# A change to a kernel

A Trainium2 kernel in raw Bass. Each change is traced through the code before it is run; then its result is given, and at the end why.

## The inputs

The reference program's inputs, by name, type and shape:

~~~text
x: float32 [8, 64, 1024]
ctx_2048: float32 [8, 1601, 1024]
mask_BxSx4224_bf0: bool [8, 64, 2112]
L0_xattn_wq: float32 [1024, 1024]
L0_xattn_wk: float32 [1024, 1024]
L0_xattn_wv: float32 [1024, 1024]
L0_xattn_wo: float32 [1024, 1024]
L0_attn_w_qkv: float32 [3072, 1024]
L0_attn_w_out: float32 [1024, 1024]
L0_ffn_Wg: float32 [8, 1024, 1024]
L0_ffn_Wu: float32 [8, 1024, 1024]
L0_ffn_Wd: float32 [8, 1024, 1024]
L0_ffn_Wr: float32 [1024, 8]
L0_ffn_temperature: float32 [1]
~~~

## The kernel

This version passes the check below. Parts that the changes do not touch are left out, as marked.

~~~python
import concourse.bass as bass
from concourse import mybir
from contextlib import ExitStack
F32 = mybir.dt.float32
F32R = mybir.dt.float32r
BF16 = mybir.dt.bfloat16
I32 = mybir.dt.int32
ALU = mybir.AluOpType
ACT = mybir.ActivationFunctionType
AX = mybir.AxisListType
P = 128
B, QL, D, KV = 8, 64, 1024, 1601
C = D // P
TOK = B * QL
TT = TOK // P
H, DH = 16, 64
NE, F = 8, 1024
HALF = 512
UNIT = 2048
RING = 4
AHEAD = RING - 1
KFULL = 3 * HALF
KREM = KV - KFULL
KTAIL = KREM + 1
KEYS = KV + QL
NCH = 14
EPS = 1e-5
U_Q, U_K, U_V = 0, 4, 8
U_KEYS0 = 12
PER_BATCH = 14
U_WO = U_KEYS0 + B * PER_BATCH
U_QKV = U_WO + 4
U_WOUT = U_QKV + 12
U_FFN = U_WOUT + 4
PER_EXPERT = 12
W_FFN = U_FFN - B * PER_BATCH
O_LN1 = 0
O_QK = O_LN1 + 8
O_V = O_QK + 16
O_WO = O_V + 8
O_LN2 = O_WO + 8
O_QKV = O_LN2 + 8
O_WOUT = O_QKV + 24
O_LN3 = O_WOUT + 8
O_FFN = O_LN3 + 8
CAP = 256
NT = CAP // P
ITEMS = 2 * NE
assert NT * P == CAP and 2 * CAP == TOK
ROPE = 3 * DH
LIST = 5
ROUTE = CAP + NE + NE * NE + 3 * TT
SCALE = 1.0 / 32.0
HEAD_SCALE = 0.125
CENTER = 0.36787944117144233
LOWER = 0.21231792754821915
UPPER = 0.5
def released():
    silent, table = 0, []
    def unit(sem, value):
        nonlocal silent
        if sem is None:
            silent += 1
            sem, value = "unit_used", silent
        table.append((sem, value))
    def projection(base, groups):
        for g in range(groups):
            unit(None, 0)
            unit("out_ready", base + 4 * (g + 1))
# ... lines 70 to 89 left out
class Steps:
    def __init__(self, engine, sem):
        self.engine, self.sem, self.n, self.k, self.i, self.per = engine, sem, 0, 0, 0, 0
    def done(self, ins):
        ins.then_inc(self.sem, 1)
        self.k += 1
    def wait(self):
        self.engine.wait_ge(self.sem, self.n + self.k + self.per * self.i)
    def loop(self, i, per):
        self.n, self.k, self.i, self.per = self.n + self.k, 0, i, per
    def end(self, turns):
        assert self.k == self.per, (self.k, self.per)
        self.n, self.k, self.i, self.per = self.n + self.per * turns, 0, 0, 0
def perceiver_block(nc, x_d, ctx_d, keys_d, tail_d, w_d, wr_d, temp_d, ident_d, rope_d, route_d, count_d, out_d):
    with ExitStack() as ctx:
        def sb(name, shape, dt=F32):
            return ctx.enter_context(nc.sbuf_tensor(name, shape, dt))
        def sem(name):
            return ctx.enter_context(nc.semaphore(name))
        new_k_d = nc.dram_tensor("new_keys_t", (P, C, TOK), F32).ap()
        x_mid_d = nc.dram_tensor("x_mid", (P, TT * D), F32).ap()
        new_v_d = nc.dram_tensor("new_values", (TOK, D), F32).ap()
        x_norm_d = nc.dram_tensor("x_norm", (TOK, D), F32).ap()
        ps = ctx.enter_context(nc.psum_tensor("ps", [P, 8, HALF], F32))
        raw = sb("raw", [P, RING, UNIT])
        hi = sb("hi", [P, RING, UNIT], F32R)
        lo = sb("lo", [P, RING, UNIT], F32R)
# ... lines 117 to 123 left out
        eps = sb("eps", [P, 1])
# ... lines 125 to 128 left out
        small = sb("small", [P, 15, TT * NE])
# ... lines 130 to 179 left out
        hpt_ready = sem("hpt_ready")
        hpt_evac = sem("hpt_evac")
        ho_ready = sem("ho_ready")
        ho_hi = sem("ho_hi")
        ho_split = sem("ho_split")
        wr_hi_done = sem("wr_hi_done")
        wr_split = sem("wr_split")
        logits_ready = sem("logits_ready")
        logits_out = sem("logits_out")
        logits_turned = sem("logits_turned")
        z_ready = sem("z_ready")
        ez_ready = sem("ez_ready")
        dist_ready = sem("dist_ready")
        edist_ready = sem("edist_ready")
        silu_done = sem("silu_done")
        rope_loaded = sem("rope_loaded")
        route_loaded = sem("route_loaded")
        count_loaded = sem("count_loaded")
        member_ready = sem("member_ready")
        rank_ready = sem("rank_ready")
        counts_ready = sem("counts_ready")
        routed = sem("routed")
        x_norm_stored = sem("x_norm_stored")
        sel_built = sem("sel_built")
        list_summed = sem("list_summed")
        list_ready = sem("list_ready")
        target_ready = sem("target_ready")
        gathered = [sem(f"gathered{n}") for n in range(NT)]
        rows_turned = sem("rows_turned")
        xg_hi = sem("xg_hi")
        xg_done = sem("xg_done")
        gu_ready = sem("gu_ready")
        h_split = sem("h_split")
        y_ready = sem("y_ready")
        y_done = sem("y_done")
        scattered = sem("scattered")
        pool_passed = sem("pool_passed")
        meta_ready = sem("meta_ready")
        with ExitStack() as phase:
            def pb(name, shape, dt=F32):
                return phase.enter_context(nc.sbuf_tensor(name, shape, dt))
            qs = pb("qs", [P, 2, C, P], F32R)
            pt = pb("pt", [P, NCH, P], F32R)
            S = pb("scores", [P, 2, KEYS])
            lorow = pb("lorow", [QL, 2, HALF])
            olo = pb("olo", [QL, D])
            O = pb("attended", [QL, D])
# ... lines 227 to 230 left out
            wr_raw = pb("wr_raw", [P, C, NE])
            temp = small[:, 14, 31:32]
        with ExitStack() as phase:
            qk = pb("qk", [P, TT, 2 * D])
            sc = pb("head_scores", [P, 2, D])
            qkt = pb("qkt", [P, 2 * C, P])
            pth = pb("pth", [P, H, QL])
            heads = pb("heads", [P, 3, H])
            rope_c = pb("rope_c", [P, ROPE])
            cos_t, sin_t, mask_t = (rope_c[:, j * DH:(j + 1) * DH] for j in range(3))
            hmx, hsum, hinv = (heads[:, j, :] for j in range(3))
            rope_a, rope_b = sc[:, 0, :].rearrange("p (s n) -> p s n", s=2), sc[:, 1, :].rearrange("p (s n) -> p s n", s=2)
            xn2 = sc[:, :, :]
        with ExitStack() as phase:
            with ExitStack() as early:
                def eb(name, shape, dt=F32):
                    return early.enter_context(nc.sbuf_tensor(name, shape, dt))
                rows = eb("rows", [P, NT, D])
                y = eb("y", [P, NT, D])
                sel = eb("sel", [P, TT, CAP], BF16)
                token_w = eb("token_w", [P, TT, ITEMS, LIST], BF16)
                item_list = eb("item_list", [P, TT, LIST], BF16)
                listed = eb("listed", [P, NT, LIST])
                slot_token = eb("slot_token", [P, NT])
                slot_w = eb("slot_w", [P, NT])
                source = eb("source", [P, NT], I32)
                target = eb("target", [P, 2, NT], I32)
                target_w = eb("target_w", [P, NT])
            pb("qk_space", [P, TT, 2 * D])
            h_hi = pb("h_hi", [P, C, CAP], F32R)
            h_lo = pb("h_lo", [P, C, CAP], F32R)
            count_c = pb("count_c", [P, 2 * P])
            earlier, ones = count_c[:, 0:P], count_c[:, P:2 * P]
            route_c = pb("route_c", [P, ROUTE])
            places = route_c[:, 0:CAP]
            expert_ids = route_c[:, CAP:CAP + NE]
            earlier_expert = route_c[:, CAP + NE:CAP + NE + NE * NE]
            token_id, token_p, token_t = (route_c[:, CAP + NE + NE * NE + j * TT:CAP + NE + NE * NE + (j + 1) * TT]
                                          for j in range(3))
        logits_t = xq[0:NE, TT * D:TT * D + TOK]
        silu = xq[:, TT * D:TT * D + 2 * CAP].rearrange("p (s n) -> p s n", s=2)
        xg = act_hi
        def xn_rows(n, t):
            if n == 2 and t >= 2:
                return qkt[:, :, :].rearrange("p (s c) n -> p s (c n)", s=2)[:, t - 2, :]
            return (xn1 if n == 0 else xn2)[:, t % 2, :]
        v = x
        free = released()
        release = {"gu_ready": gu_ready, "y_ready": y_ready, "out_ready": out_ready, "unit_used": unit_used,
                   "s_ready": s_ready, "o_ready": o_ready}
        assert len(free) == U_FFN + NE * PER_EXPERT
        block = ctx.enter_context(nc.Block())
        @block.sync
        def _(sp):
            def load(k, src, per=0, i=0, dst=None):
                if k >= RING:
                    sp.wait_ge(lo_done, k - RING + 1 + per * i)
                sp.dma_start(raw[:, k % RING, :] if dst is None else dst, src).then_inc(landed[k % RING], 16)
            def load_keys(k, b, per=0, i=0, first=False):
                for u in range(6):
                    load(k + u, keys_d[b, u], per, i)
                view = raw[:, (k + 6) % RING, 0:C * (KTAIL + QL)].rearrange("p (c n) -> p c n", c=C)
                load(k + 6, tail_d[b], per, i, view[:, :, 0:KTAIL])
                if first:
                    for s in range(2):
                        sp.wait_ge(kv_stored[s], 16 * 8)
                sp.dma_start(view[:, :, KTAIL:], new_k_d[:, :, bass.ds(b * QL, QL)]).then_inc(new_landed, 16)
            def load_values(k, b, per=0, i=0):
                for u in range(6):
                    load(k + u, ctx_d[b, 2 * P * u:2 * P * (u + 1), :].rearrange("(j p) d -> p j d", p=P), per, i,
                         raw[:, (k + u) % RING, :].rearrange("p (j d) -> p j d", j=2))
                load(k + 6, ctx_d[b, KFULL:KV, :], per, i, raw[0:KREM, (k + 6) % RING, 0:D])
                sp.dma_start(raw[0:QL, (k + 6) % RING, D:2 * D],
                             new_v_d[bass.ds(b * QL, QL), :]).then_inc(new_landed, 16)
# ... lines 305 to 336 left out
        def _(pool):
# ... lines 338 to 358 left out
            for t in range(TT):
                pool.wait_ge(xn_ready, 2 * TT + t + 1)
                pool.dma_start(x_norm_d[t * P:(t + 1) * P, :], xn_rows(2, t)).then_inc(x_norm_stored, 16)
            pool.dma_start(out_d.rearrange("(t p) d -> p t d", p=P), x[:, :, :]).then_inc(scattered, 16)
            def gather(e):
                pool.wait_ge(list_ready, e + 1)
                pool.sem_inc(pool_passed, 1)
                pool.wait_ge(x_norm_stored, 16 * TT)
                for n in range(NT):
                    pool.indirect_dma_start(rows[:, n, :], None, x_norm_d,
                                            bass.IndirectOffsetOnAxis(ap=source[:, n:n + 1], axis=0))\
                        .then_inc(gathered[n], 16)
            def scatter(e):
                for g in range(2):
                    for n in range(NT):
                        pool.wait_ge(y_done, 4 * e + (2 * g + n + 2))
                        pool.sem_inc(pool_passed, 1)
                        pool.wait_ge(scattered, 16)
                        pool.indirect_dma_start(out_d.rearrange("t (g d) -> (t g) d", g=2),
                                                bass.IndirectOffsetOnAxis(ap=target[:, g, n:n + 1], axis=0),
                                                y[:, n, g * HALF:(g + 1) * HALF], None, compute_op=ALU.add)\
                            .then_inc(scattered, 16)
            gather(0)
            for e in range(NE):
                if e + 1 < NE:
                    gather(e + 1)
                scatter(e)
            pool.wait_ge(scattered, 64 * NE + 16)
            pool.wait_ge(meta_ready, 1)
            more = pool.value_load(meta[0:1, 0:1], min_val=0, max_val=NE)
            with pool.If(more > 0):
                with pool.Fori(0, more) as j:
                    gather(j + NE)
                    scatter(j + NE)
                    pool.wait_ge(scattered, 64 * j + (64 * (NE + 1) + 16))
        TURN_BANK = 2
        LIST_BANK = 5
        Y_BANK = (6, 2)
        LN_BANK = (4, 0, 4)
        KEY_LAST, VALUE_LAST = "keys", "values"
        def part(buf, k, kind):
            if kind == KEY_LAST:
                return buf[:, k % RING, 0:C * (KTAIL + QL)]
            if kind == VALUE_LAST:
                return buf[0:KREM, k % RING, :]
            return buf[:, k % RING, :]
        def kind_of(pos):
            return {6: KEY_LAST, 13: VALUE_LAST}.get(pos % PER_BATCH)
        @block.scalar
        def _(act):
            def split(k, per=0, i=0, kind=None, used=None):
                act.wait_ge(landed[k % RING], 16 * (per // RING) * i + 16 * (k // RING + 1))
                if kind:
                    b2 = (k - U_KEYS0 - 6) // 7
                    act.wait_ge(new_landed, 16 * (b2 + 1) + 16 * (per // 7) * i)
                if used:
                    act.wait_ge(*used)
                elif k >= RING:
                    name, value = free[k - RING + per]
                    grows = free[k - RING + 2 * per][1] - value
                    act.wait_ge(release[name], grows * i + (value - grows) if per else value)
                act.activation(part(hi, k, kind), part(raw, k, kind), ACT.Copy).then_inc(hi_done, 1)
            def norm(n, base, after=lambda t: None):
                for t in range(TT):
                    act.wait_ge(stats_ready, TT * n + t + 1)
                    act.activation(std[:, t:t + 1], mv[:, t, 1:2], ACT.Sqrt, bias=eps[:, 0:1]).then_inc(std_ready, 1)
                for j in range(2 * TT):
                    t, h = j // 2, j % 2
                    act.wait_ge(out_ready, base + j + 1)
                    act.activation(act_hi[:, 4 * h:4 * h + 4, t * P:(t + 1) * P],
                                   ps[:, LN_BANK[n] + j % 4, :].rearrange("p (c n) -> p c n", c=4),
                                   ACT.Copy).then_inc(ln_hi, 1)
                    if h:
                        after(t)
            def first_units(t):
                if t > 0:
                    split(t - 1)
            act.wait_ge(eps_set, 1)
            norm(0, O_LN1, first_units)
            act.wait_ge(router_loaded, 16)
            act.activation(wr_hi[:, :, :], wr_raw[:, :, :], ACT.Copy).then_inc(wr_hi_done, 1)
            for k in range(U_Q, U_KEYS0):
                split(k + AHEAD)
            def q_hi(s, b, i=0):
                if s >= 2:
                    act.wait_ge(s_ready, 4 * (s - 1) + 8 * i)
                act.activation(qs[:, s % 2, :, 0:QL], q[:, b, :, :], ACT.Copy).then_inc(q_hi_done, 1)
            def score_rows(s, j, i=0):
                n = 4 * s + j
                w = HALF if j < 3 else KTAIL + QL
                act.wait_ge(s_ready, n + 1 + 8 * i)
                if n >= 2:
                    act.wait_ge(s_evac, n - 1 + 8 * i)
                act.activation(lorow[:, j % 2, 0:w], ps[QL:P, j, 0:w], ACT.Copy).then_inc(lorow_ready, 1)
            def exps(s, i=0):
                act.wait_ge(negmax_ready, s + 1 + 2 * i)
                act.activation(S[0:QL, s % 2, :], S[0:QL, s % 2, :], ACT.Exp, bias=nb[:, s % 2:s % 2 + 1], scale=SCALE,
                               accum_out=sums[:, s % 2:s % 2 + 1]).then_inc(p_ready, 1)
            def ot_hi(s, b, i=0):
                act.wait_ge(ot_ready, s + 1 + 2 * i)
                act.activation(act_hi[:, :, bass.ds(b * QL, QL)], ps[:, 6, :].rearrange("p (c n) -> p c n", c=C),
                               ACT.Copy).then_inc(ot_hi_done, 1)
            def step(s, i=0, loop=False, nxt=True):
                per = 2 * PER_BATCH if loop else 0
                k0 = U_KEYS0 + 7 + PER_BATCH * s
                for pos in range(0 if nxt else 7, PER_BATCH):
# ... lines 465 to 475 left out
                    if pos == (4 if nxt else 7):
                        if not nxt:
                            ot_hi(s - 1, s - 1)
                        for h, (a, e) in enumerate(((0, 8), (8, NCH))):
                            act.wait_ge(pt_ready, 2 * s + h + 1 + 4 * i)
                            act.activation(pt[:, a:e, 0:QL],
                                           ps[:, 4 + h, 0:(e - a) * QL].rearrange("p (k n) -> p k n", n=QL),
                                           ACT.Copy).then_inc(pt_hi_done, 1)
                    if pos == 10 and nxt:
                        exps(s + 1, i)
                    if pos == 8 and nxt:
                        q_hi(s + 2, 2 * i + (s + 2), i)
                    if pos == 13:
                        act.wait_ge(o_ready, s + 1 + 2 * i)
                        act.activation(olo[:, :], ps[QL:P, 6:8, :].rearrange("p a n -> p (a n)"),
                                       ACT.Copy).then_inc(olo_ready, 1)
                if not nxt:
                    split(k + AHEAD)
# ... lines 494 to 502 left out
            with act.Fori(0, 3) as i:
                step(1, i, True)
                step(2, i, True)
            step(7, nxt=False)
            ot_hi(7, 7)
            for k in range(U_WO, U_QKV):
# ... lines 509 to 513 left out
            def heads_t(t):
                for w in range(2):
                    act.wait_ge(tq_ready, 2 * t + w + 1)
                    act.activation(qkt[:, C * w:C * (w + 1), :].rearrange("p c n -> p (c n)"),
                                   ps[:, 2 * w:2 * w + 2, :].rearrange("p a n -> p (a n)"),
                                   ACT.Copy).then_inc(tq_evac, 1)
            def heads_exp(t):
                act.wait_ge(hs_shifted, t + 1)
                act.activation(sc[:, t % 2, :], sc[:, t % 2, :], ACT.Exp).then_inc(hs_exp, 1)
            act.activation(small[:, 14, 30:31], eps[:, :], ACT.Exp)
            heads_t(0)
            heads_t(1)
            heads_exp(0)
            for t in range(TT):
                act.wait_ge(hpt_ready, t + 1)
                for a in range(2):
                    for b in range(2):
                        heads_a = pth[b * QL:(b + 1) * QL, :, :].rearrange("p (m a) n -> p m a n", a=2)[:, :, a, :]
                        act.activation(heads_a, ps[a * QL:(a + 1) * QL, 0:2, :].rearrange("p k (j n) -> p (k j) n", n=P)
                                       [:, :, b * QL:(b + 1) * QL], ACT.Copy).then_inc(hpt_evac, 1)
                if t + 1 < TT:
                    heads_exp(t + 1)
                act.wait_ge(ho_ready, t + 1)
                act.activation(act_hi[:, :, t * P:(t + 1) * P].rearrange("p c (b n) -> p b c n", b=2),
                               ps[:, 6:8, :].rearrange("p b (c n) -> p b c n", c=C), ACT.Copy).then_inc(ho_hi, 1)
                if t + 2 < TT:
                    heads_t(t + 2)
            for k in range(U_WOUT, U_FFN):
                split(k + AHEAD)
            norm(2, O_LN3)
            act.activation(small[:, 14, 29:30], eps[:, :], ACT.Exp).then_inc(y_done, 1)
            act.wait_ge(logits_ready, 1)
            act.activation(logits_t, ps[0:NE, 0, 0:TOK], ACT.Copy).then_inc(logits_out, 1)
            act.wait_ge(z_ready, 1)
            act.activation(small[:, 1, :], small[:, 0, :], ACT.Exp, scale=-1.0).then_inc(ez_ready, 1)
            act.wait_ge(dist_ready, 1)
            act.activation(small[:, 5, :], small[:, 4, :], ACT.Exp, scale=-1.0 / 0.1).then_inc(edist_ready, 1)
            act.activation(small[:, 6, :], small[:, 4, :], ACT.Exp, scale=-1.0 / 0.3).then_inc(edist_ready, 1)
            def turned_hi(e):
                for b in range(4):
                    act.wait_ge(rows_turned, 4 * e + (b + 1))
                    act.activation(xg[:, 2 * b:2 * b + 2, 0:CAP],
                                   ps[:, TURN_BANK + b, :].rearrange("p (c n) -> p c n", c=2),
                                   ACT.Copy).then_inc(xg_hi, 1)
            def item(e, u0, first, more):
                if first:
                    for k in range(AHEAD):
                        split(u0 + k, PER_EXPERT, e)
                    turned_hi(e)
                for k in range(PER_EXPERT):
                    if more or k + AHEAD < PER_EXPERT:
                        split(u0 + k + AHEAD, PER_EXPERT, e, used=(gu_ready, 8 * e + 1) if k == 0 else None)
                    if k < 8:
                        act.wait_ge(gu_ready, 8 * e + (k + 1))
                        act.activation(silu[:, k % 2, :], ps[:, k % 2, 0:CAP], ACT.Silu).then_inc(silu_done, 1)
                    if k == 7 and more:
                        turned_hi(e + 1)
                    if k in (9, 11):
                        g = (k - 9) // 2
                        act.wait_ge(target_ready, e + 1)
                        for n in range(NT):
                            act.wait_ge(y_ready, 4 * e + (2 * g + n + 1))
                            act.activation(y[:, n, g * HALF:(g + 1) * HALF], ps[:, Y_BANK[g] + n, :], ACT.Copy,
                                           scale=target_w[:, n:n + 1]).then_inc(y_done, 1)
            turned_hi(0)
            with act.Fori(0, NE - 1) as e:
                item(e, U_FFN, False, True)
            item(NE - 1, U_FFN, False, False)
            act.wait_ge(meta_ready, 1)
            more = act.value_load(meta[0:1, 0:1], min_val=0, max_val=NE)
            with act.If(more > 0):
                with act.Fori(0, more) as j:
                    item(j + NE, U_FFN, True, False)
        @block.vector
        def _(dve):
            steps = Steps(dve, dve_step)
            def split(k, per=0, i=0, kind=None):
                dve.wait_ge(hi_done, k + 1 + per * i)
                dve.tensor_tensor(part(lo, k, kind), part(raw, k, kind), part(hi, k, kind),
                                  ALU.subtract).then_inc(lo_done, 1)
            def norm(n, base, rows, after=lambda t: None):
                def normalise(t):
                    dve.wait_ge(std_ready, TT * n + t + 1)
                    steps.done(dve.reciprocal(rstd[:, t:t + 1], std[:, t:t + 1]))
                    steps.wait()
                    if t >= 2 and n < 2:
                        dve.wait_ge(out_ready, base + 2 * (t - 2) + 2)
                    dve.tensor_scalar(xn_rows(n, t), x[:, t, :], mv[:, t, 0:1], rstd[:, t:t + 1],
                                      ALU.subtract, ALU.mult).then_inc(xn_ready, 1)
                def transposed_lo(t):
                    for h in range(2):
                        j = 2 * t + h
                        to = (slice(None), slice(4 * h, 4 * h + 4), slice(t * P, (t + 1) * P))
                        dve.wait_ge(ln_hi, 2 * TT * n + j + 1)
                        dve.tensor_tensor(act_lo[to], ps[:, LN_BANK[n] + j % 4, :].rearrange("p (c n) -> p c n", c=4),
                                          act_hi[to], ALU.subtract).then_inc(evacuated, 1)
                for t in range(TT):
                    rows(t)
                    for h in range(2):
                        steps.done(dve.bn_stats(stats[:, t, h, :], x[:, t, h * HALF:(h + 1) * HALF]))
                    steps.wait()
                    dve.bn_aggr(mv[:, t, :], stats[:, t, :, :].rearrange("p h n -> p (h n)")).then_inc(stats_ready, 1)
                    if t in (1, 2) or (n == 2 and t == 3):
                        normalise(t - 1)
                if n == 2:
                    normalise(3)
                for t in range(TT):
                    transposed_lo(t)
                    if n < 2 and t < 2:
                        normalise(2 + t)
                    after(t)
            dve.memset(eps[:, :], EPS).then_inc(eps_set, 1)
            def first_units(t):
                if t > 0:
                    split(t - 1)
# ... lines 629 to 654 left out
            def q_lo(s, b, i=0):
                dve.wait_ge(q_hi_done, s + 1 + 2 * i)
                dve.tensor_tensor(qs[:, s % 2, :, QL:P], q[:, b, :, :], qs[:, s % 2, :, 0:QL],
                                  ALU.subtract).then_inc(q_split, 1)
            def score_add(s, j, i=0):
                n = 4 * s + j
                w = HALF if j < 3 else KTAIL + QL
                at = j * HALF if j < 3 else KFULL - 1
                dve.wait_ge(lorow_ready, n + 1 + 8 * i)
                if j == 3:
                    dve.wait_ge(s_evac, n + 8 * i)
                dve.tensor_tensor(S[0:QL, s % 2, at:at + w], ps[0:QL, j, 0:w], lorow[:, j % 2, 0:w],
                                  ALU.add).then_inc(s_evac, 1)
            def row_max(s, i=0):
                dve.wait_ge(s_evac, 4 * s + 4 + 8 * i)
                steps.done(dve.tensor_reduce(mx[:, s % 2:s % 2 + 1], S[0:QL, s % 2, :], AX.X, ALU.max))
                steps.wait()
                dve.tensor_scalar(nb[:, s % 2:s % 2 + 1], mx[:, s % 2:s % 2 + 1], -SCALE, None,
                                  ALU.mult).then_inc(negmax_ready, 1)
            def ot_lo(s, b, i=0):
                dve.wait_ge(ot_hi_done, s + 1 + 2 * i)
                dve.tensor_tensor(act_lo[:, :, bass.ds(b * QL, QL)], ps[:, 6, :].rearrange("p (c n) -> p c n", c=C),
                                  act_hi[:, :, bass.ds(b * QL, QL)], ALU.subtract).then_inc(ot_split, 1)
            def step(s, i=0, loop=False, nxt=True):
                per = 2 * PER_BATCH if loop else 0
                k0 = U_KEYS0 + 7 + PER_BATCH * s
                for pos in range(0 if nxt else 7, PER_BATCH):
# ... lines 682 to 704 left out
                    if pos == 13:
                        dve.wait_ge(olo_ready, s + 1 + 2 * i)
                        dve.tensor_tensor(O[:, :], ps[0:QL, 6:8, :].rearrange("p a n -> p (a n)"), olo[:, :],
                                          ALU.add).then_inc(o_evac, 1)
                        steps.done(dve.reciprocal(rinv[:, s % 2:s % 2 + 1], sums[:, s % 2:s % 2 + 1]))
                        dve.wait_ge(o_evac, s + 1 + 2 * i)
# ... lines 711 to 732 left out
            def residual(u0, base, first_bank, n, ln_base):
                def add(g, t):
                    dve.wait_ge(out_ready, base + g * TT + t + 1)
                    to = x[:, t, g * HALF:(g + 1) * HALF]
                    dve.tensor_tensor(to, ps[:, (first_bank + 4 * g) % 8 + t, :], to, ALU.add).then_inc(evacuated, 1)
                def rows(t):
                    add(1, t)
                    dve.wait_ge(evacuated, base + TT + t + 1)
# ... lines 741 to 752 left out
            def rope(g, t, i):
# ... lines 754 to 765 left out
                steps.wait()
                dve.tensor_tensor(qk[:, t, bass.ds(i * D + g * HALF, HALF)], a, b, ALU.add).then_inc(evacuated, 1)
            with dve.Fori(0, 2) as i:
                steps.loop(i, 24)
# ... lines 770 to 784 left out
            def heads_scores(t):
                dve.wait_ge(hs_ready, t + 1)
                s3 = sc[:, t % 2, :].rearrange("p (h n) -> p h n", n=DH)
                dve.scalar_tensor_tensor(out=s3, in0=ps[:, 4:6, :].rearrange("p a (c n) -> p (a c) n", n=DH),
                                         scalar=HEAD_SCALE, in1=mask_t.unsqueeze(1).to_broadcast([P, H, DH]),
                                         op0=ALU.mult, op1=ALU.add).then_inc(hs_used, 1)
                dve.wait_ge(hs_used, t + 1)
                steps.done(dve.tensor_reduce(hmx, s3, AX.X, ALU.max))
                steps.wait()
                dve.tensor_tensor(s3, s3, hmx.unsqueeze(2).to_broadcast([P, H, DH]),
                                  ALU.subtract).then_inc(hs_shifted, 1)
            def heads_norm(t):
                s3 = sc[:, t % 2, :].rearrange("p (h n) -> p h n", n=DH)
                dve.wait_ge(hs_exp, t + 1)
                steps.done(dve.tensor_reduce(hsum, s3, AX.X, ALU.add))
                steps.wait()
                steps.done(dve.reciprocal(hinv, hsum))
                steps.wait()
                dve.tensor_tensor(s3, s3, hinv.unsqueeze(2).to_broadcast([P, H, DH]),
                                  ALU.mult).then_inc(hp_ready, 1)
            def heads_out(t):
                dve.wait_ge(ho_hi, t + 1)
                to = [a[:, :, t * P:(t + 1) * P].rearrange("p c (b n) -> p b c n", b=2) for a in (act_lo, act_hi)]
                dve.tensor_tensor(to[0], ps[:, 6:8, :].rearrange("p b (c n) -> p b c n", c=C), to[1],
                                  ALU.subtract).then_inc(ho_split, 1)
# ... lines 810 to 818 left out
            def sm(j):
                return small[:, j, :]
            def sm3(j):
                return small[:, j, :].rearrange("p (t e) -> p t e", e=NE)
            def dep(ins):
                steps.done(ins)
                steps.wait()
# ... lines 826 to 852 left out
            dep(dve.scalar_tensor_tensor(out=sm(13), in0=sm(11), scalar=2.0, in1=sm(6),
                                         op0=ALU.is_lt, op1=ALU.mult))
            def normalised(j, at):
                dep(dve.tensor_reduce(small[:, 14, at:at + TT], sm3(j), AX.X, ALU.add))
                dep(dve.tensor_scalar(small[:, 14, at:at + TT], small[:, 14, at:at + TT], 1e-8, None, ALU.max))
                dep(dve.reciprocal(small[:, 14, at + TT:at + 2 * TT], small[:, 14, at:at + TT]))
                dep(dve.tensor_tensor(sm3(j), sm3(j),
                                      small[:, 14, at + TT:at + 2 * TT].unsqueeze(2).to_broadcast([P, TT, NE]),
                                      ALU.mult))
# ... lines 862 to 871 left out
            def three_parts(items):
                w, rest = item_w[:, :, items], item_slot[:, :, items]
                dep(dve.tensor_copy(token_w[:, :, items, 2], w))
                dep(dve.tensor_tensor(rest, w, token_w[:, :, items, 2], ALU.subtract))
                dep(dve.tensor_copy(token_w[:, :, items, 3], rest))
                dep(dve.tensor_tensor(token_w[:, :, items, 4], rest, token_w[:, :, items, 3], ALU.subtract))
# ... lines 878 to 891 left out
            def build_list(e, of, later=True):
                if later:
                    dve.wait_ge(list_summed, e)
                for t in range(TT):
                    dve.tensor_scalar(sel[:, t, :], places, item_slot[:, t, of], None,
                                      ALU.is_equal).then_inc(sel_built, 1)
                dve.tensor_copy(item_list[:, :, :], token_w[:, :, of, :].rearrange("p t a k -> p t (a k)"))\
                   .then_inc(sel_built, 1)
            def take_list(e, later=True):
                dve.wait_ge(list_summed, e + 1)
                dep(dve.tensor_copy(listed[:, :, :], ps[:, LIST_BANK, 0:NT * 8].rearrange("p (n k) -> p n k", k=8)
                                    [:, :, 0:LIST]))
                if later:
                    dve.wait_ge(rows_turned, 4 * e)
                dve.tensor_tensor(source[:, :], listed[:, :, 0], listed[:, :, 1], ALU.add).then_inc(list_ready, 1)
                steps.done(dve.tensor_tensor(slot_token[:, :], listed[:, :, 0], listed[:, :, 1], ALU.add))
                dep(dve.tensor_tensor(slot_w[:, :], listed[:, :, 3], listed[:, :, 4], ALU.add))
                dep(dve.tensor_tensor(slot_w[:, :], slot_w[:, :], listed[:, :, 2], ALU.add))
            def take_target(e):
                dve.wait_ge(scattered, 64 * e + 16)
                for g in range(2):
                    steps.done(dve.tensor_scalar(target[:, g, :], slot_token[:, :], 2.0, float(g), ALU.mult, ALU.add))
                steps.wait()
                dve.tensor_copy(target_w[:, :], slot_w[:, :]).then_inc(target_ready, 1)
            build_list(0, slice(0, 1), False)
            count, number, has = (small[:, 2, j * NE:(j + 1) * NE] for j in range(3))
            dve.tensor_copy(count, ps[:, 1, 0:NE]).then_inc(routed, 1)
            take_list(0, False)
            dve.wait_ge(routed, 1)
            dep(dve.tensor_scalar(has, count, float(CAP), None, ALU.is_gt))
            dep(dve.memset(number[:, 0:1], 0.0))
            for e in range(NE - 1):
                dep(dve.tensor_tensor(number[:, e + 1:e + 2], number[:, e:e + 1], has[:, e:e + 1], ALU.add))
            one = small[:, 6:8, :].rearrange("p a (x e) -> p (a x) e", e=NE)
            for j in range(NE):
                steps.done(dve.scalar_tensor_tensor(out=one[:, j, :], in0=number, scalar=float(j), in1=has,
                                                    op0=ALU.is_equal, op1=ALU.mult))
            steps.wait()
            over = small[:, 3, :].rearrange("p (t e) -> p t e", e=NE)
            dep(dve.tensor_scalar(over, item_slot[:, :, 0:NE], float(CAP), None, ALU.subtract))
            both = small[:, 8:10, :].rearrange("p a (x e) -> p (a x) e", e=NE)
            for src, to in ((sm3(5), item_w), (over, item_slot)):
                for t in range(TT):
                    dep(dve.tensor_tensor(both, one, src[:, t:t + 1, :].to_broadcast([P, NE, NE]), ALU.mult))
                    dep(dve.tensor_reduce(to[:, t, NE:ITEMS], both, AX.X, ALU.add))
                if to is item_w:
                    three_parts(slice(NE, ITEMS))
            dep(dve.tensor_tensor(both, one, expert_ids.unsqueeze(1).to_broadcast([P, NE, NE]), ALU.mult))
            dep(dve.tensor_reduce(small[:, 10, 1:NE + 1], both, AX.X, ALU.add))
            dep(dve.tensor_reduce(small[:, 10, 0:1], has, AX.X, ALU.add))
            dve.tensor_copy(meta[:, :], small[:, 10, 0:NE + 1]).then_inc(meta_ready, 1)
            dve.wait_ge(meta_ready, 1)
            def turned_lo(e):
                for b in range(4):
                    dve.wait_ge(xg_hi, 4 * e + (b + 1))
                    dve.tensor_tensor(xg[:, 2 * b:2 * b + 2, CAP:2 * CAP],
                                      ps[:, TURN_BANK + b, :].rearrange("p (c n) -> p c n", c=2),
                                      xg[:, 2 * b:2 * b + 2, 0:CAP], ALU.subtract).then_inc(xg_done, 1)
            def item(e, u0, first, more):
                if first:
                    for k in range(AHEAD):
                        split(u0 + k, PER_EXPERT, e)
                    build_list(e, bass.ds(e, 1))
                    take_list(e)
                    turned_lo(e)
                take_target(e)
                for k in range(PER_EXPERT):
                    if more or k + AHEAD < PER_EXPERT:
                        split(u0 + k + AHEAD, PER_EXPERT, e)
                    if k < 8:
                        dve.wait_ge(silu_done, 8 * e + (k + 1))
                        steps.done(dve.tensor_tensor(silu[:, k % 2, :], ps[:, k % 2, CAP:2 * CAP],
                                                     silu[:, k % 2, :], ALU.mult))
                        steps.wait()
                        steps.done(dve.tensor_copy(h_hi[:, k, :], silu[:, k % 2, :]))
                        steps.wait()
                        dve.tensor_tensor(h_lo[:, k, :], silu[:, k % 2, :], h_hi[:, k, :],
                                          ALU.subtract).then_inc(h_split, 1)
                    if k == 1 and more:
                        build_list(e + 1, bass.ds(e + 1, 1))
                    if k == 3 and more:
                        take_list(e + 1)
                    if k == 7 and more:
                        turned_lo(e + 1)
            turned_lo(0)
            with dve.Fori(0, NE - 1) as e:
                steps.loop(e, 22)
                item(e, U_FFN, False, True)
                steps.end(NE - 1)
            item(NE - 1, U_FFN, False, False)
            more = dve.value_load(meta[0:1, 0:1], min_val=0, max_val=NE)
            with dve.If(more > 0):
                with dve.Fori(0, more) as j:
                    steps.loop(j, 22)
                    item(j + NE, U_FFN, True, False)
                    steps.end(0)
        @block.tensor
        def _(pe):
            def unit_ready(k, per=0, i=0):
                pe.wait_ge(lo_done, k + 1 + per * i)
            def three(out, a_hi, a_lo, b_hi, b_lo, first, last):
                pe.matmul(out, a_hi, b_hi, start=first, stop=False)
                pe.matmul(out, a_hi, b_lo, start=False, stop=False)
                return pe.matmul(out, a_lo, b_hi, start=False, stop=last)
            def norm(n, base, t):
                if n == 0 and t == 0:
                    pe.wait_ge(ident_loaded, 16)
                pe.wait_ge(xn_ready, TT * n + t + 1)
                for h in range(2):
                    j = 2 * t + h
                    if j >= 4 or n > 0:
                        pe.wait_ge(evacuated, base + j - 3 if j >= 4 else base - TT)
                    for c in range(4):
                        ins = pe.transpose(ps[:, LN_BANK[n] + j % 4, c * P:(c + 1) * P],
                                           xn_rows(n, t)[:, (4 * h + c) * P:(4 * h + c + 1) * P], ident)
                    ins.then_inc(out_ready, 1)
            def stationary_unit(k, out, wait, per=0, i=0):
                unit_ready(k, per, i)
                for j in range(2):
                    wait(j)
                    for c in range(C):
                        at = slice(j * D + c * P, j * D + (c + 1) * P)
                        ins = three(ps[:, out(j), :], hi[:, k % RING, at], lo[:, k % RING, at],
                                    act_hi[:, c, :], act_lo[:, c, :], c == 0, c == C - 1)
                    yield ins
            def projection(u0, base, first_bank=4, per=0, i=0, out_per=0, before=lambda half, t: None):
                for g in range(2):
                    bank = (first_bank + 4 * g) % 8
# ... lines 1020 to 1043 left out
                    def bank_free(j):
                        pe.wait_ge(evacuated, O_QK + 2 * k + j - 3 + 8 * i)
# ... lines 1046 to 1070 left out
            def turned(out, rows, after_wait):
                if after_wait:
                    return pe.matmul(out, rows, ident[0:QL, 0:QL], start=True, stop=True)
                return pe.transpose(out, rows, ident[0:QL, 0:QL])
            def turn_o(s, i=0):
                pe.wait_ge(o_norm, s + 1 + 2 * i)
                for c in range(C):
                    ins = turned(ps[:, 6, c * QL:(c + 1) * QL], O[:, c * P:(c + 1) * P], c == 0)
                ins.then_inc(ot_ready, 1)
            def step(s, i=0, loop=False, nxt=True):
                per = 2 * PER_BATCH if loop else 0
                k0 = U_KEYS0 + 7 + PER_BATCH * s
# ... lines 1083 to 1129 left out
            step(7, nxt=False)
            def before_wo(half, t):
                if half == 0 and t == 0:
                    pe.wait_ge(ot_split, B - 2)
                    pe.wait_ge(s_evac, 4 * B)
                elif half == 0 and t == 2:
                    turn_o(7)
                elif half == 0 and t == 3:
                    pe.wait_ge(ot_split, B)
            projection(U_WO, O_WO, 0, before=before_wo)
            def before_qkv(half, t):
                pe.wait_ge(evacuated, O_LN2 + 2 * t + half + 1)
                if half == 0 and t < 2:
                    norm(1, O_LN2, t + 2)
# ... lines 1144 to 1193 left out
            for n in range(2):
                pe.wait_ge(evacuated, O_LN3 + TT * (n + 1))
                cols = slice(n * (TOK // 2), (n + 1) * (TOK // 2))
                for c in range(C):
                    ins = three(ps[0:NE, 0, cols], wr_hi[:, c, :], wr_lo[:, c, :], act_hi[:, c, cols],
                                act_lo[:, c, cols], c == 0, c == C - 1)
            ins.then_inc(logits_ready, 1)
# ... lines 1201 to 1206 left out
            pe.wait_ge(count_loaded, 16)
            member = small[:, 0, :].rearrange("p (t e) -> p t e", e=NE)
            for t in range(TT):
                ins = pe.matmul(ps[:, 1, 0:NE], ones, member[:, t, :], start=(t == 0), stop=(t == TT - 1))
            ins.then_inc(counts_ready, 1)
            ins = pe.matmul(ps[:, 0, 0:TT * NE], earlier, small[:, 0, :], start=True, stop=False)
            for t in range(1, TT):
                for u in range(t):
                    ins = pe.matmul(ps[:, 0, t * NE:(t + 1) * NE], ones, member[:, u, :],
                                    start=False, stop=(t == TT - 1 and u == t - 1))
            ins.then_inc(rank_ready, 1)
            def list_item(e):
                pe.wait_ge(sel_built, (TT + 1) * e + (TT + 1))
                for n in range(NT):
                    for t in range(TT):
                        ins = pe.matmul(ps[:, LIST_BANK, 8 * n:8 * n + LIST], sel[:, t, n * P:(n + 1) * P],
                                        item_list[:, t, :], start=(t == 0), stop=(t == TT - 1))
                ins.then_inc(list_summed, 1)
            def turn_rows(e):
                pe.wait_ge(list_ready, e + 1)
                for n in range(NT):
                    pe.wait_ge(gathered[n], 16 * e + 16)
                for b in range(4):
                    for c in range(2):
                        for n in range(NT):
                            ins = pe.transpose(ps[:, TURN_BANK + b, c * CAP + n * P:c * CAP + (n + 1) * P],
                                               rows[:, n, (2 * b + c) * P:(2 * b + c + 1) * P], ident)
                    ins.then_inc(rows_turned, 1)
            def item(e, u0, first, more):
                if first:
                    pe.wait_ge(y_done, 4 * e + 1)
                    list_item(e)
                    turn_rows(e)
                pe.wait_ge(xg_done, 4 * e + 4)
                for f in range(8):
                    k = u0 + f
                    unit_ready(k, PER_EXPERT, e)
                    if f >= 2:
                        pe.wait_ge(h_split, 8 * e + (f - 1))
                    elif f == 0:
                        pe.wait_ge(routed, 1)
                    for j in range(2):
                        for c in range(C):
                            at = slice(j * D + c * P, j * D + (c + 1) * P)
                            ins = three(ps[:, f % 2, j * CAP:(j + 1) * CAP], hi[:, k % RING, at], lo[:, k % RING, at],
                                        xg[:, c, 0:CAP], xg[:, c, CAP:2 * CAP], c == 0, c == C - 1)
                    ins.then_inc(gu_ready, 1)
                    if f == 2 and more:
                        list_item(e + 1)
                if more:
                    pe.wait_ge(y_done, 4 * e + 1)
                    turn_rows(e + 1)
                for g in range(2):
                    for half in range(2):
                        k = u0 + 8 + 2 * g + half
                        if g == 0:
                            pe.wait_ge(h_split, 8 * e + 4 * (half + 1))
                        elif half == 0 and more:
                            pe.wait_ge(xg_done, 4 * e + 8)
                        if half == 0:
                            pe.wait_ge(y_done, 4 * e + 1)
                        unit_ready(k, PER_EXPERT, e)
                        for n in range(NT):
                            for c in range(4):
                                cc = 4 * half + c
                                rows_of = slice(n * P, (n + 1) * P)
                                cols = slice(c * HALF, (c + 1) * HALF)
                                ins = three(ps[:, Y_BANK[g] + n, :], h_hi[:, cc, rows_of], h_lo[:, cc, rows_of],
                                            hi[:, k % RING, cols], lo[:, k % RING, cols], cc == 0, cc == C - 1)
                            if half == 1:
                                ins.then_inc(y_ready, 1)
                        if half == 0:
                            ins.then_inc(unit_used, 1)
            list_item(0)
            turn_rows(0)
            with pe.Fori(0, NE - 1) as e:
                item(e, U_FFN, False, True)
            item(NE - 1, U_FFN, False, False)
            pe.wait_ge(meta_ready, 1)
            more = pe.value_load(meta[0:1, 0:1], min_val=0, max_val=NE)
            with pe.If(more > 0):
                with pe.Fori(0, more) as j:
                    item(j + NE, U_FFN, True, False)
def kernel(**inputs):
    import numpy as np
# ... lines 1292 to 1294 left out
    def stationary(w):
        return w.reshape(C, P, -1, P).transpose(2, 1, 0, 3).reshape(-1, P, D)
    def pairs(a, b):
        return np.stack([a, b], axis=2).reshape(-1, P, UNIT)
    def moving(w):
        return w.reshape(2, 4, P, -1, HALF).transpose(3, 0, 2, 1, 4).reshape(-1, P, UNIT)
# ... lines 1301 to 1324 left out
    at = CAP + NE + NE * NE
# ... lines 1326 to 1346 left out
    args = [nc.dram_tensor(k, v.shape, F32, kind="ExternalInput").ap() for k, v in arrays.items()]
    out = nc.dram_tensor("out", (TOK, D), F32, kind="ExternalOutput").ap()
# ... lines 1349 to 1352 left out
~~~

## The check

Each version is built for the chip and then run in the instruction-level simulator with its race detector on. The run must end, and the outputs must be finite and agree with the reference within bounds. A version can fail by a data race, a semaphore race, a deadlock, NaN or inf, wrong values, a read of memory that it has not written, or a refusal by the build. The simulator fills memory that was never written with NaN and refuses most reads of bytes that still belong to an earlier tile.

## Change 1, to the kernel above

~~~diff
--- before.py
+++ after.py
@@ -192,6 +192,8 @@
         dist_ready = sem("dist_ready")
         edist_ready = sem("edist_ready")
         silu_done = sem("silu_done")
+        gu_lo_done = sem("gu_lo_done")
+        gu_summed = sem("gu_summed")
         rope_loaded = sem("rope_loaded")
         route_loaded = sem("route_loaded")
         count_loaded = sem("count_loaded")
@@ -247,6 +249,7 @@
                     return early.enter_context(nc.sbuf_tensor(name, shape, dt))
                 rows = eb("rows", [P, NT, D])
                 y = eb("y", [P, NT, D])
+                gu_space = eb("gu_space", [P, 4, 2, CAP])
                 sel = eb("sel", [P, TT, CAP], BF16)
                 token_w = eb("token_w", [P, TT, ITEMS, LIST], BF16)
                 item_list = eb("item_list", [P, TT, LIST], BF16)
@@ -269,6 +272,8 @@
                                           for j in range(3))
         logits_t = xq[0:NE, TT * D:TT * D + TOK]
         silu = xq[:, TT * D:TT * D + 2 * CAP].rearrange("p (s n) -> p s n", s=2)
+        gu_lo = gu_space[:, 0:2, :, :]
+        gu = gu_space[:, 2:4, :, :]
         xg = act_hi
         def xn_rows(n, t):
             if n == 2 and t >= 2:
@@ -391,9 +396,9 @@
                     gather(j + NE)
                     scatter(j + NE)
                     pool.wait_ge(scattered, 64 * j + (64 * (NE + 1) + 16))
-        TURN_BANK = 2
+        TURN_BANK = 4
         LIST_BANK = 5
-        Y_BANK = (6, 2)
+        Y_BANK = (0, 2)
         LN_BANK = (4, 0, 4)
         KEY_LAST, VALUE_LAST = "keys", "values"
         def part(buf, k, kind):
@@ -565,7 +570,10 @@
                         split(u0 + k + AHEAD, PER_EXPERT, e, used=(gu_ready, 8 * e + 1) if k == 0 else None)
                     if k < 8:
                         act.wait_ge(gu_ready, 8 * e + (k + 1))
-                        act.activation(silu[:, k % 2, :], ps[:, k % 2, 0:CAP], ACT.Silu).then_inc(silu_done, 1)
+                        act.activation(gu_lo[:, k % 2, :, :], ps[:, 2 * (k % 2):2 * (k % 2) + 2, CAP:2 * CAP],
+                                       ACT.Copy).then_inc(gu_lo_done, 1)
+                        act.wait_ge(gu_summed, 8 * e + (k + 1))
+                        act.activation(silu[:, k % 2, :], gu[:, k % 2, 0, :], ACT.Silu).then_inc(silu_done, 1)
                     if k == 7 and more:
                         turned_hi(e + 1)
                     if k in (9, 11):
@@ -954,13 +962,18 @@
                     build_list(e, bass.ds(e, 1))
                     take_list(e)
                     turned_lo(e)
-                take_target(e)
+                if first:
+                    take_target(e)
                 for k in range(PER_EXPERT):
                     if more or k + AHEAD < PER_EXPERT:
                         split(u0 + k + AHEAD, PER_EXPERT, e)
                     if k < 8:
+                        dve.wait_ge(gu_lo_done, 8 * e + (k + 1))
+                        dve.tensor_tensor(gu[:, k % 2, :, :], ps[:, 2 * (k % 2):2 * (k % 2) + 2, 0:CAP],
+                                          gu_lo[:, k % 2, :, :], ALU.add).then_inc(gu_summed, 1)
+                        dve.wait_ge(gu_summed, 8 * e + (k + 1))
                         dve.wait_ge(silu_done, 8 * e + (k + 1))
-                        steps.done(dve.tensor_tensor(silu[:, k % 2, :], ps[:, k % 2, CAP:2 * CAP],
+                        steps.done(dve.tensor_tensor(silu[:, k % 2, :], gu[:, k % 2, 1, :],
                                                      silu[:, k % 2, :], ALU.mult))
                         steps.wait()
                         steps.done(dve.tensor_copy(h_hi[:, k, :], silu[:, k % 2, :]))
@@ -969,6 +982,8 @@
                                           ALU.subtract).then_inc(h_split, 1)
                     if k == 1 and more:
                         build_list(e + 1, bass.ds(e + 1, 1))
+                    if k == 3 and not first:
+                        take_target(e)
                     if k == 3 and more:
                         take_list(e + 1)
                     if k == 7 and more:
@@ -1242,14 +1257,16 @@
                     k = u0 + f
                     unit_ready(k, PER_EXPERT, e)
                     if f >= 2:
-                        pe.wait_ge(h_split, 8 * e + (f - 1))
+                        pe.wait_ge(gu_summed, 8 * e + (f - 1))
                     elif f == 0:
                         pe.wait_ge(routed, 1)
                     for j in range(2):
                         for c in range(C):
                             at = slice(j * D + c * P, j * D + (c + 1) * P)
-                            ins = three(ps[:, f % 2, j * CAP:(j + 1) * CAP], hi[:, k % RING, at], lo[:, k % RING, at],
-                                        xg[:, c, 0:CAP], xg[:, c, CAP:2 * CAP], c == 0, c == C - 1)
+                            bank = 2 * (f % 2) + j
+                            pe.matmul(ps[:, bank, :], hi[:, k % RING, at], xg[:, c, :], start=c == 0, stop=False)
+                            ins = pe.matmul(ps[:, bank, 0:CAP], lo[:, k % RING, at], xg[:, c, 0:CAP],
+                                            start=False, stop=c == C - 1)
                     ins.then_inc(gu_ready, 1)
                     if f == 2 and more:
                         list_item(e + 1)
@@ -1259,6 +1276,8 @@
                 for g in range(2):
                     for half in range(2):
                         k = u0 + 8 + 2 * g + half
+                        if half == 0:
+                            pe.wait_ge(gu_summed, 8 * e + (7 + g))
                         if g == 0:
                             pe.wait_ge(h_split, 8 * e + 4 * (half + 1))
                         elif half == 0 and more:
~~~

### Trace

**Step 1. The diff in order.**
- New semaphores `gu_lo_done` and `gu_summed`.
- `gu_space` [P, 4, 2, CAP] joins the `early` stack. `gu_lo` is slots 0:2 and `gu` is slots 2:4.
- `TURN_BANK` 2→4 (banks 4..7) and `Y_BANK` (6,2)→(0,2) (banks 0,1 and 2,3). `LIST_BANK` stays 5.
- ACT `item`: a copy of cols CAP:2*CAP of two banks to `gu_lo`, a wait on `gu_summed`, then Silu from `gu`.
- DVE `item`: an add into `gu`, the multiply reads `gu`, and `take_target` moves to k == 3 when not `first`.
- PE `item`: f uses banks 2*(f%2)+j, with one 512-wide and one 256-wide matmul per c. The f >= 2 gate becomes `gu_summed`, and each y half 0 gains a `gu_summed` wait.

**Step 2. Space and aliasing.** Does `early` outgrow the `qk_space` laid over it? Per partition: rows 8192, y 8192, gu_space 8192, sel 2048, token_w 640, item_list 40, listed 40, the five small tiles 8+8+8+16+8. The sum is 27392 bytes, and `qk_space` is 4*2048*4 = 32768. `h_hi` therefore still starts beyond it. The new bytes 16384..24575 belonged to the attention phase's `qk`. They are first written by ACT at k = 0, after `gu_ready`, which follows the whole router phase.

**Step 3. Matmul arithmetic.** Is the three-term product kept? `xg[:, c, :]` is 512 wide: hi in 0:256, lo in 256:512. The first matmul gives hi·hi and hi·lo, and the second adds lo·hi onto 0:256. `start` at c = 0 clears the bank's bits, as the Trainium skill's PSUM page says, and j = 0 and j = 1 now own different banks. 512 fp32 is exactly one bank. DVE adds cols 0:CAP to `gu_lo`, so the sum is right. That add has only one PSUM input, and ACT writes SBUF, so the operands are legal.

**Step 4. The new handshake.** At k = 0, e = 0: PE raises `gu_ready` to 1, ACT copies (`gu_lo_done` 1), DVE adds (`gu_summed` 1) and waits for it, ACT runs Silu, and DVE multiplies after `silu_done` 1. At f = 2, PE waits `gu_summed` 1 before rewriting banks 0,1, so both readers are finished: the ACT copy precedes the DVE add. At e = 3, f = 7, PE waits 24+6 = 30, the add of k = 5, which used the same banks 2,3.

`gu_lo` slot 0 is rewritten at k = 2 only after `gu_ready` 3, which is behind that gate. `gu` slot 0 is rewritten by DVE after its own wait on `silu_done` 1. `silu` slot 0 is rewritten by ACT after `gu_summed` 3, and that add follows `h_lo` of k = 0 in DVE's strict FIFO. No circular wait appears: ACT issues split(k+3) before waiting on `gu_summed`, and DVE does its split before its add.

**Step 5. `take_target` moved.** Can `take_list(e+1)` overwrite `slot_token` first? Both sit at k == 3 with the target first. It waits `scattered` 64e+16, satisfied by scatter(e-1). Pool needs only gather(e) before that, whose `list_ready` e+1 came in the preceding item. ACT needs `target_ready` only from k = 9 on. The step count stays 22.

**Step 6. Banks 4..7.** turn_rows(0) writes banks 4..7. Norm 2 used those banks, and PE waited `evacuated, O_LN3 + TT * (n + 1)` to +8 before the logits. List sums in bank 5: list_item(e+1) at f = 2 follows `xg_done` 4e+4. turn_rows(e+1) waits `list_ready` e+2, raised after the `listed` copy. Both users of bank 5 are ordered. The lines for turning the logits (1201-1206) are left out.

**Step 7. Banks 0..3 inside one item.** Y g = 0 writes banks 0,1 after `gu_summed` 8e+7, the add of k = 6, the last gu reader of 0,1. Y g = 1 writes 2,3 after 8e+8, the add of k = 7. Both are closed by the added `pe.wait_ge(gu_summed, 8 * e + (7 + g))`.

**Step 8. Banks 0,1 across items.** Who protects the y result of item e from f = 0 of item e+1? Before the change y stood in 6,7,2,3 and gu in 0,1, so no wait was needed there. Take e = 0. ACT at k = 9 does `split(u0+12)`, then waits `y_ready` 1 and 2 and reads `ps[:, Y_BANK[0] + n, :]`, banks 0 and 1, raising `y_done` to 2 and 3.

PE, after y g = 0, runs g = 1. Its waits are `gu_summed` 8, `xg_done` 8, `y_done` 1 and `unit_ready` of units 10 and 11. It then enters item 1, where `first` is False:
- `xg_done` 4*1+4 = 8, from turned_lo(1) at DVE k = 7, before any y read;
- `unit_ready(U_FFN, 12, 1)`, the unit ACT split at k = 9 before its y reads, followed by DVE's own split, which does not wait on `y_done`;
- `routed` 1, old.

None carries `y_done` 2 or 3. PE then issues `pe.matmul(ps[:, bank, :], ..., start=c == 0)` into bank 0. The ACT read of bank 0 and this write are unordered.

**Step 9. Banks 2,3 across items.** f = 1 of item 1 writes banks 2,3. Its waits add only `unit_ready` of unit 13, which ACT splits at k = 10. ACT reads y g = 1 from banks 2,3 at k = 11, after split(14). That read follows the last event PE has seen, so `y_done` 4 and 5 are not waited for either. The first PE wait covering them is `pe.wait_ge(y_done, 4 * e + 1)` with e = 1, before turn_rows(2), after all eight f units of item 1.

Could f = 2 or later close it? `gu_summed` 9 comes from the add of k = 0 in item 1, by way of ACT's copy after its item 0 reads. That orders f = 2 and 3, but f = 0 and f = 1 have already written.

**Step 10. Does data order rescue it?** Typical timing may keep them apart for banks 0,1, since PE runs 48 g = 1 matmuls meanwhile. That is no wait. The Trainium skill's PSUM page also makes TensorE-write against ScalarE-read on one bank × quadrant a collision, so semaphore ordering by bank is required. The same pair recurs on each of the seven item boundaries. The `first` path is covered by `pe.wait_ge(y_done, 4 * e + 1)`.

**Step 11. Weighing.** Arithmetic, space, handshake, target move and turn banks close on printed lines. The one open fault is the reuse of banks 0..3 by gu of item e+1 without waiting for the y reads of item e. It is met first at f = 0 of item 1 and again at f = 1, and a detector working from waits should report it before any value is compared. If only actual overlap counted, the run could get through. The forecast is an unordered PSUM access between TensorE and ScalarE.

Verdict before the run: it fails with a data race (chance of passing: 14 in 100).

### Result

The version failed with a data race.

~~~text
PsumBankConflict: PSUM bank conflict (core 0): PE WRITE(ps) and the earlier Activation READ(ps) both use PSUM bank 0, partitions 0-31, and nothing orders them: the earlier instruction is Activation instruction #338 and engine PE is only synchronized with Activation instructions through #337.
Prior Instruction I-1817 : ACT Activation wait:S[y_ready]>=R[Activation_tmp_1814] out=[dt.float32@y_set:[[2048, 128], [1, 512]]] in=[dt.float32@ps_set:[[4096, 128], [1, 512]], 0, dt.float32@target_w_set:[[2, 128], [1, 1]], 0] func=ActivationFunctionType.Copy  update:S[y_done]++1
Current Instruction I-6500 :  PE Matmult wait:S[routed]>=1 out=[dt.float32@ps_set:[[4096, 128], [1, 512]]] in=[dt.float32r@act_hi_set:[[4096, 128], [1, 512]], dt.float32r@hi_set:[[8192, 128], [1, 128]]] start_tensor_calc=True stop_tensor_calc=False tile_size=(128, 128) tile_position=(0, 0) 
~~~

## Trying a fix

Steps 8 and 9 found this fault: Activation #338 (I-1817) is the y read of bank 0, PE's I-6500 is f = 0 of item 1, and PE is synchronized only through #337. One `y_done` wait at f = 0 must cover banks 0 to 3.

~~~diff
--- before.py
+++ after.py
@@ -1261,4 +1261,5 @@
                     elif f == 0:
                         pe.wait_ge(routed, 1)
+                        pe.wait_ge(y_done, 4 * e + 1)
                     for j in range(2):
                         for c in range(C):
~~~

At item e the count 4e + 1 holds the initial increment and all four y reads of every earlier item, so f = 0 and f = 1 both follow the reads of banks 0 to 3. For e = 0 it is already met. ACT's k = 9 and k = 11 need only y results and units PE has finished with, so no cycle appears. A fault hidden in later items or in the values remains possible, but the printed waits look closed. Chance of passing: 86 in 100.

The patched version passed the check.

The run confirms that the added order removes the reported conflict without a deadlock; the patched version was not run on a chip. It cures the fault but over-orders: f = 0 also awaits the g = 1 reads of banks 2 and 3, giving up that overlap. "One `y_done` wait at f = 0 must": separate waits at f = 0 and f = 1 would serve. "need only y results and units": k = 9 and 11 also await `target_ready`, and their splits await `landed`; neither depends on f = 0 of the next item.

## Why change 1 failed

Two engines that use one PSUM bank and quadrant need a wait that covers the earlier access itself. The message applies that rule, and the Trainium skill's PSUM page gives it. Before the change, separate banks for y and gu were the protection. On a chip an overlap raises `PSUM_COLLISION` and corrupts the read. Whether the timings would overlap was not run.

The trace in hindsight. Step 8 decided it: it listed PE's waits at f = 0 and found none that covers the ACT read of bank 0.

Step 9 has one false sentence: "The first PE wait covering them is `pe.wait_ge(y_done, 4 * e + 1)` with e = 1". The first cover is `gu_summed` 8 * 1 + 1 = 9 at f = 2, through ACT's item 1 copy, as the same step says later. Step 2 says that bytes 16384..24575 "are first written by ACT"; the upper half is `gu`, which DVE writes.

The other numbers checked recount correctly: 27392 bytes, 22 steps, 48 matmuls and seven boundaries. The result settles step 11's doubt, since missing waits are reported. The f = 1 race on banks 2 and 3 was not reported by itself; the patched version's wait at f = 0 covers it too. Step 6 left the turning of the logits to unseen lines.

To carry over. When a change moves PSUM results onto banks that the next loop trip writes again, list for each bank every wait before the first write there, and check that one of them follows the last read of that bank in the previous trip, not merely an earlier instruction on the reading engine.
